# A change to a kernel

A Trainium2 kernel in raw Bass. Each change is traced through the code before it is run; then its result is given, and at the end why.

## The inputs

From the reference program:

~~~python
kernel_name = 'mk_flamingo_gated_d4_seqx_r8_96be85'
~~~

The reference program's inputs, by name, type and shape:

~~~text
x: float32 [4, 256, 256]
ctx_1024: float32 [4, 256, 128]
g_xattn: float32 [4]
g_ffn: float32 [4]
L0_xattn_Wq: float32 [128, 128]
L0_xattn_bq: float32 [128]
L0_xattn_Wk: float32 [128, 128]
L0_xattn_bk: float32 [128]
L0_ffn_gate_w: float32 [64, 256]
L0_ffn_w_gate: float32 [64, 256, 128]
L0_ffn_w_up: float32 [64, 256, 128]
L0_ffn_w_down: float32 [64, 128, 256]
L1_xattn_in_proj_w: float32 [256, 128]
L1_xattn_conv_w: float32 [256, 4]
L1_xattn_conv_b: float32 [256]
L1_xattn_x_proj_w: float32 [40, 256]
L1_xattn_dt_proj_w: float32 [256, 8]
L1_xattn_dt_proj_b: float32 [256]
L1_xattn_A_log: float32 [256, 16]
L1_xattn_D: float32 [256]
L1_ffn_A: float32 [64, 16, 256]
L1_ffn_B: float32 [64, 256, 16]
L1_ffn_W: float32 [256, 256]
L1_ffn_bias: float32 [256]
L2_xattn_Wq: float32 [256, 2048]
L2_xattn_Wk: float32 [128, 2048]
L2_xattn_Wv: float32 [128, 2048]
L2_xattn_Wo: float32 [2048, 256]
L2_xattn_gq: float32 [128]
L2_xattn_gk: float32 [128]
L2_ffn_Wr: float32 [8, 256]
L2_ffn_Wg: float32 [8, 176, 256]
L2_ffn_Wu: float32 [8, 176, 256]
L2_ffn_Wd: float32 [8, 256, 176]
L2_ffn_Wsg: float32 [352, 256]
L2_ffn_Wsu: float32 [352, 256]
L2_ffn_Wsd: float32 [256, 352]
L3_xattn_in_proj_w: float32 [256, 128]
L3_xattn_conv_w: float32 [256, 1, 4]
L3_xattn_conv_b: float32 [256]
L3_xattn_x_proj_w: float32 [40, 256]
L3_xattn_dt_proj_w: float32 [256, 8]
L3_xattn_dt_proj_b: float32 [256]
L3_xattn_A_log: float32 [256, 16]
L3_xattn_D: float32 [256]
L3_ffn_gate_w: float32 [32, 256]
L3_ffn_Wg: float32 [32, 256, 96]
L3_ffn_Wu: float32 [32, 256, 96]
L3_ffn_Wd: float32 [32, 96, 256]
L3_ffn_cWg: float32 [16, 256, 128]
L3_ffn_cWu: float32 [16, 256, 128]
L3_ffn_cWd: float32 [16, 128, 256]
~~~

## The kernel

This version passes the check below. Parts that the changes do not touch are left out, as marked.

~~~python
from contextlib import ExitStack
import concourse.bass as bass
from concourse import mybir
F32 = mybir.dt.float32
BF16 = mybir.dt.bfloat16
I32 = mybir.dt.int32
U32 = mybir.dt.uint32
ALU = mybir.AluOpType
ACT = mybir.ActivationFunctionType
AX_X = mybir.AxisListType.X
ds = bass.ds
P = 128
B, S, D = 4, 256, 256
C = 128
T = B * S
NT = T // P
HD = D // P
TPB = S // P
HALF = 512
# ... lines 20 to 24 left out
class Link:
    def __init__(self, eng, sem):
        self.eng, self.sem, self.base, self.i, self.per, self.n = eng, sem, 0, None, 0, 0
    def enter(self, i, per):
        self.i, self.per, self.n = i, per, 0
# ... lines 30 to 33 left out
    def __call__(self, ins):
        ins.then_inc(self.sem, 1)
        if self.i is None:
            self.base += 1
            self.eng.wait_ge(self.sem, self.base)
        else:
            self.n += 1
            self.eng.wait_ge(self.sem, self.i * self.per + (self.base + self.n))
def flamingo_kernel(nc, A, out):
    with ExitStack() as ctx:
        def sb(name, shape, dt=F32):
            return ctx.enter_context(nc.sbuf_tensor(name, shape, dt))
# ... lines 46 to 48 left out
        bank = [ctx.enter_context(nc.psum_tensor(f"bank{i}", [P, HALF], F32)) for i in range(8)]
# ... lines 50 to 57 left out
        rstd = sb("rstd", [P, NT])
# ... lines 59 to 62 left out
        def area(at, *shape):
            n = 1
            for k in shape:
                n *= k
            assert at + n <= ARENA, (at, n)
            v = arena[:, at:at + n]
            if len(shape) == 2:
                v = v.rearrange("p (a b) -> p a b", a=shape[0])
            elif len(shape) == 3:
                v = v.rearrange("p (a b c) -> p a b c", a=shape[0], b=shape[1])
            return v
# ... lines 74 to 80 left out
        gwT = sb("gwT", [P, HD, 64])
# ... lines 82 to 97 left out
        def prep_sp(sp):
# ... lines 99 to 105 left out
            sp.dma_start(gates[:, 0, :], A["g_xattn"].rearrange("(a n) -> a n", a=1).to_broadcast([P, LAYERS])).then_inc(s_ld_g, 16)
            sp.dma_start(gates[:, 1, :], A["g_ffn"].rearrange("(a n) -> a n", a=1).to_broadcast([P, LAYERS])).then_inc(s_ld_g, 16)
            ssm_loads_sp(sp)
        def prep_pool(pool):
            link = pool_link
            link(nc.gpsimd.memset(ident[:, :], 0.0))
            nc.gpsimd.affine_select(out=ident[:, :], in_=ident[:, :], compare_op=ALU.not_equal, fill=1.0, base=0,
                                    pattern=[[-1, P]], channel_multiplier=1).then_inc(s_const, 1)
            nc.gpsimd.memset(minus_half[:, :], -0.5).then_inc(s_const, 1)
        def prep_pe(pe, first, last_group):
            if first == 0:
                pe.wait_ge(s_const, 2)
            for n in range(first, last_group):
                blocks, dst = prep_groups[n]
# ... lines 120 to 125 left out
                if n == 4:
                    pe.wait_ge(s_center[0], 2)
                    pe.wait_ge(s_ld_ssm, 16 * 18)
                    pe.wait_ge(s_yT, NT // 2)
# ... lines 130 to 137 left out
        def prep_act(act, first, last_group):
            for n in range(first, last_group):
                blocks, dst = prep_groups[n]
                act.wait_ge(s_prep_t, n + 1)
                nc.scalar.copy(dst, bank[n % 2][0:dst.shape[0], 0:dst.shape[1]]).then_inc(s_prep, 1)
# ... lines 143 to 149 left out
        s_yT = sem("s_yT")
# ... lines 151 to 162 left out
        def norm_dve(dve, k):
            for j in range(NT // 2):
                dve.wait_ge(s_rstd, NT // 2 * k + j + 1)
                for i in (2 * j, 2 * j + 1):
                    nc.vector.tensor_scalar(y[:, i, :], x[:, i, :], moments[:, i, 0:1], rstd[:, i:i + 1],
                                            ALU.subtract, ALU.mult).then_inc(s_y, 1)
# ... lines 169 to 173 left out
        def norm_pe(pe, k, t, use=None):
            for j in range(NT // 2):
                pe.wait_ge(s_y, NT * k + 2 * j + 2)
                m = t * NT // 2 + j
                if m >= 2:
                    pe.wait_ge(s_yT, m - 1)
                for h in range(HD):
                    for i in range(2):
                        last = nc.tensor.transpose(bank[m % 2][:, (2 * h + i) * P:(2 * h + i + 1) * P],
                                                   y[:, 2 * j + i, h * P:(h + 1) * P], ident[:, :])
                last.then_inc(s_yT_t, 1)
                if use and j:
                    pe.wait_ge(s_yT, m)
                    use(j - 1)
            if use:
                pe.wait_ge(s_yT, (t + 1) * NT // 2)
                use(NT // 2 - 1)
        def centered_dve(dve, rows):
# ... lines 192 to 194 left out
            nc.vector.tensor_scalar(rows, rows, moments[0:n, 0, 0:1], None, ALU.subtract).then_inc(s_center[0], 1)
        def rows_turn_pe(pe, b, t, banks):
            m = t * NT // 2 + b
            if m >= 2:
                pe.wait_ge(s_yT, m - 1)
            for h in range(HD):
                for i in range(2):
                    last = nc.tensor.transpose(bank[banks[b % 2]][:, (2 * h + i) * P:(2 * h + i + 1) * P],
                                               x[:, 2 * b + i, h * P:(h + 1) * P], ident[:, :])
            last.then_inc(s_yT_t, 1)
        def rows_turn_act(act, b, t, banks):
            act.wait_ge(s_yT_t, t * NT // 2 + b + 1)
            nc.scalar.copy(yT[:, :, 2 * b * P:(2 * b + 2) * P],
                           bank[banks[b % 2]][:, :].rearrange("p (h n) -> p h n", h=HD)).then_inc(s_yT, 1)
        def pair_logits(to, width, weights):
            def use(j):
                for i in (2 * j, 2 * j + 1):
                    for h in range(HD):
                        use.last = nc.tensor.matmul(to[:, i * width:(i + 1) * width], yT[:, h, i * P:(i + 1) * P],
                                                    weights[:, h, :], start=(h == 0), stop=(h == HD - 1))
            return use
        def norm_act(act, t):
            for j in range(NT // 2):
                m = t * NT // 2 + j
                act.wait_ge(s_yT_t, m + 1)
                nc.scalar.copy(yT[:, :, 2 * j * P:(2 * j + 2) * P],
                               bank[m % 2][:, :].rearrange("p (h n) -> p h n", h=HD)).then_inc(s_yT, 1)
        SSM = ("L1_xattn_", "L3_xattn_")
        DI, DS, DR, DC = 256, 16, 8, 4
        HC = DI // P
        NB = 4
        GB = DS // NB
# ... lines 227 to 272 left out
        s_ssm_B = [sem(f"s_ssm_B{r}") for r in range(2)]
        s_ssm_C = [sem(f"s_ssm_C{r}") for r in range(2)]
# ... lines 275 to 295 left out
        def ssm_loads_sp(sp):
            for m, name in enumerate(SSM):
# ... lines 298 to 307 left out
                for dst, src in loads:
                    sp.dma_start(dst, src).then_inc(s_ld_ssm, 16)
            sp.dma_start(g_wr[:, :], A["L2_ffn_Wr"]).then_inc(s_ld_ssm, 16)
            sp.dma_start(e_gw[:, :], A["L3_ffn_gate_w"]).then_inc(s_ld_ssm, 16)
        def ssm_A_act(act):
            act.wait_ge(s_ld_ssm, 16 * 18)
            flat = ssm_A[:, :, :, :].rearrange("p m c n -> p (m c n)")
            act_link(nc.scalar.activation(flat, flat, ACT.Exp))
            nc.scalar.mul(flat, flat, -1.0).then_inc(s_A, 1)
# ... lines 317 to 337 left out
        def ssm_u_act(act, m):
            for c in range(HC):
                act.wait_ge(s_sp_v, HC * m + c + 1)
                nc.scalar.activation(ssm_u[:, c, :], ssm_v[:, c, :], ACT.Silu).then_inc(s_sp_u, 1)
# ... lines 342 to 347 left out
        def ssm_conv_dve(dve, m, c, taps):
            dve.wait_ge(s_sp_pad, 4 * m + 2 * c + 2)
            v = ssm_v[:, c, :].rearrange("p (b l) -> p b l", b=B)
            for k in taps:
                tap = ssm_pad[:, B * c:B * (c + 1), k:k + S]
                if k == 0:
                    dve_link(nc.vector.tensor_scalar(v, tap, conv_w[:, m, c, 0:1], ssm_par[:, 0, m, c:c + 1],
                                                     ALU.mult, ALU.add))
                else:
                    last = nc.vector.scalar_tensor_tensor(out=v, in0=tap, scalar=conv_w[:, m, c, k:k + 1], in1=v,
                                                          op0=ALU.mult, op1=ALU.add)
                    if k < DC - 1:
                        dve_link(last)
                    else:
                        last.then_inc(s_sp_v, 1)
# ... lines 363 to 380 left out
        def ssm_dt_act(act, m, c):
            nc.scalar.activation(ssm_y[:, m, :, c, :], ssm_u[:, c, :].rearrange("p (b l) -> p b l", b=B), ACT.Copy,
                                 scale=ssm_par[:, 2, m, c:c + 1])
            for h in range(2):
                cols = slice(h * HALF, (h + 1) * HALF)
                act.wait_ge(s_sp_dtp, 4 * m + 2 * c + h + 1)
                bias = ssm_par[:, 1, m, c:c + 1]
# ... lines 388 to 390 left out
                nc.scalar.activation(ssm_delta[:, c, cols], ssm_e[:, c, cols], ACT.Copy, bias=2.0).then_inc(s_sp_e, 1)
# ... lines 392 to 450 left out
        def ssm_row_sp(sp, m, b, g, k):
            dst, sems = ((ssm_B, s_ssm_B), (ssm_C, s_ssm_C))[k]
            src = bc_rows[m][ds(b, 1), k * DS + g * NB:k * DS + (g + 1) * NB, :].rearrange("a n l -> a (n l)")
            sp.dma_start(dst[:, g % 2, :], src.to_broadcast([P, NB * S])).then_inc(sems[g % 2], 16)
# ... lines 455 to 467 left out
        def ssm_in_product(dve, m, b, j):
# ... lines 469 to 471 left out
            dve.wait_ge(s_ssm_B[g % 2], turns * 16 + 16)
# ... lines 473 to 493 left out
        def ssm_hC(eng, ops, m, b, j):
# ... lines 495 to 498 left out
            eng.wait_ge(s_ssm_C[g % 2], turns * 16 + 16)
            if not (isinstance(b, int) and b == 0 and j < 2):
                eng.wait_ge((s_ssm_sum, s_ssm_red)[m], b * GB * HC + (j - 1))
# ... lines 502 to 531 left out
        def ssm_out_dve(dve, m, b):
            for c in range(HC):
                dve.wait_ge(s_ssm_red, b * GB * HC + (GB - 1) * HC + c + 1)
                row = ssm_y[:, m, ds(b, 1), c, :].rearrange("p a l -> p (a l)")
                nc.vector.tensor_tensor(row, row, ssm_acc[:, c, :], ALU.add).then_inc(s_ssm_red_y, 1)
        def ssm_sum_dve(dve, m, b):
            dve.wait_ge(s_ssm_sum, m * GROUPS + (b + 1) * GB * HC)
# ... lines 539 to 545 left out
        s_z_x = sem("s_z_x")
# ... lines 547 to 551 left out
        def gated_dve(dve, m, k):
# ... lines 553 to 558 left out
            for b in range(B + 1):
# ... lines 560 to 563 left out
                if b:
                    dve.wait_ge(s_z_t, m * B + b)
                    rows = x[:, TPB * (b - 1):TPB * b, :].rearrange("p a n -> p (a n)")
                    nc.vector.scalar_tensor_tensor(out=rows, in0=bank[b % 2][:, :], scalar=tanh_g[:, 0, 2 * m + 1:2 * m + 2],
                                                   in1=rows, op0=ALU.mult, op1=ALU.add).then_inc(s_z_x, 1)
                    norm_stats(dve, range(TPB * (b - 1), TPB * b), s_z_x, m * B + b)
        def gated_pe(pe, m, turned=None):
            for b in range(B):
                pe.wait_ge(s_z_prod, m * B + b + 1)
                if b >= 2:
                    pe.wait_ge(s_z_x, m * B + b - 1)
# ... lines 575 to 581 left out
        att_q = area(0, T)
        att_k = area(T, T)
        att_e = area(2 * T, 2, TPB, S)
        att_T = area(2 * T + 2 * TPB * S, 2, TPB, S)
# ... lines 586 to 597 left out
        s_l0_x = sem("s_l0_x")
        def l0x_pe(pe):
# ... lines 600 to 605 left out
            l0x_pe_energy(pe, 0)
            l0x_pe_energy(pe, 1)
            norm_pe(pe, 0, 0)
# ... lines 609 to 635 stand in the diff
                pe.wait_ge(s_l0_exp, TPB * (b - 1))
            for i in range(TPB):
                last = nc.tensor.matmul(energy[:, i * S:(i + 1) * S],
# ... lines 639 to 641 left out
        def l0x_pe_out(pe, b):
# ... lines 643 to 652 left out
            pe.wait_ge(s_yT, NT // 2)
            if b >= 2:
                pe.wait_ge(s_l0_x, b - 1)
# ... lines 656 to 661 left out
        def l0x_act(act):
            for w in range(2):
                for h in range(2):
                    act.wait_ge(s_l0_qkp, 2 * w + h + 1)
                    dst = (att_q, att_k)[w][:, h * HALF:(h + 1) * HALF]
                    nc.scalar.activation(dst, bank[2 + 2 * w + h][:, :], ACT.Identity,
                                         bias=bqk[:, w:w + 1]).then_inc(s_l0_qk, 1)
            norm_act(act, 0)
            for b in range(B):
# ... lines 671 to 673 left out
                for i in range(TPB):
                    nc.scalar.activation(att_e[:, b % 2, i, :], bank[2 + b % 2][:, i * S:(i + 1) * S], ACT.Exp,
                                         bias=att_top[:, b % 2, i:i + 1],
                                         accum_out=att_sum[:, b % 2, i:i + 1]).then_inc(s_l0_exp, 1)
                if b == 0:
                    prep_act(act, 4, len(prep_groups))
# ... lines 680 to 690 stand in the diff
                act.wait_ge(s_l0_out, b - 1)
            nc.scalar.copy(att_T[:, b % 2, :, :].rearrange("p a b -> p (a b)"), bank[4 + b % 2][:, :]).then_inc(s_l0_attT, 1)
        def l0x_dve(dve):
# ... lines 694 to 702 left out
            for b in range(B):
                dve.wait_ge(s_l0_energy, b + 1)
                if b >= 2:
# ... lines 706 to 718 stand in the diff
        def l0x_dve_add(dve, b):
            dve.wait_ge(s_l0_out, b + 1)
# ... lines 721 to 723 left out
            nc.vector.scalar_tensor_tensor(out=rows, in0=bank[b % 2][:, :], scalar=tanh_g[:, 0, 0:1], in1=rows,
                                           op0=ALU.mult, op1=ALU.add).then_inc(s_l0_x, 1)
            norm_stats(dve, range(TPB * b, TPB * (b + 1)), s_l0_x, b + 1)
        E0, K0, CAP, F0 = 64, 8, 128, 128
        PAIRS = E0 // 2
        RING, WRING, TURN = 4, 8, 8
# ... lines 730 to 736 stand in the diff
        f0_eq = area(at, K0, E0); at += K0 * E0
        F0_W = at
# ... lines 739 to 749 left out
        f0_more = area(F0_W, SUMS - 1, NT * D)
# ... lines 751 to 753 left out
        r_oc = arena[:, r_at:r_at + 2 * K0 * CAP].rearrange("p (r k c) -> p r k c", r=2, k=K0)
        r_eq = arena[:, r_at + 2 * K0 * CAP:r_at + 2 * K0 * (CAP + E0)].rearrange("p (r k e) -> p r k e", r=2, k=K0)
        f0_mask = sb("f0_mask", [P, NT, E0], BF16)
        tri = sb("tri", [P, P], BF16)
        ones_b = sb("ones_b", [P, P], BF16)
        iota_e = sb("iota_e", [P, E0])
        iota_c = sb("iota_c", [P, CAP])
        token_1 = sb("token_1", [P, NT])
        slots = sb("slots", [P, E0], I32)
        f0_top = sb("f0_top", [P, NT])
        f0_sum = sb("f0_sum", [P, NT])
        f0_w = sb("f0_w", [P, NT, K0])
        slot_w = sb("slot_w", [P, E0])
        put = sb("put", [P, E0], I32)
        slot_none = sb("slot_none", [P, E0])
        none_row = sb("none_row", [P, 1])
# ... lines 770 to 773 left out
        s_f0_logit = sem("s_f0_logit")
        s_f0_top = sem("s_f0_top")
# ... lines 776 to 799 left out
        s_f0_sum = [sem(f"s_f0_sum{a}") for a in range(SUMS)]
        def f0_added(eng, m):
            eng.wait_ge(s_f0_sum[m % SUMS], 16 * (m // SUMS + 1))
# ... lines 803 to 809 stand in the diff
        todo = [w for c in range(HC) for w in f0_work[c]] + [("group", q // TURN, q % TURN) for q in range(GROUPS)]
        cost = [(6.5, 6.9, 3.7)[w[2]] if w[0] == "dt" else 4.75 for w in todo]
# ... lines 812 to 820 left out
        def f0_const_pool(pool):
            nc.gpsimd.memset(f0_zero, 0.0).then_inc(s_f0_zero, 1)
            nc.gpsimd.iota(none_row[:, :], [[1, 1]], base=T + 1, channel_multiplier=1, allow_small_or_imprecise_dtypes=True)
            pool_link(nc.gpsimd.memset(tri[:, :], 1.0))
            nc.gpsimd.affine_select(out=tri[:, :], in_=tri[:, :], compare_op=ALU.is_gt, fill=0.0, base=0,
                                    pattern=[[1, P]], channel_multiplier=-1)
# ... lines 827 to 832 stand in the diff
            def load(n):
                for m, name in enumerate(("L0_ffn_w_gate", "L0_ffn_w_up", "L0_ffn_w_down")):
# ... lines 835 to 838 left out
                    sp.dma_start(f0_weight(m, n), src[:, ds(2 * n, 2), :]).then_inc(s_f0_w[n % WRING], 16)
            return load
# ... lines 841 to 849 stand in the diff
                load(n)
            sp.wait_ge(s_l0_x, B)
            sp.dma_start(f0_sums[0][0:T, :].rearrange("(i p) d -> p i d", p=P), x[:, :, :]).then_inc(s_f0_init, 16)
# ... lines 853 to 857 left out
            sp.dma_start(l1_bias[:, :], A["L1_ffn_bias"].rearrange("(a n) -> a n", a=1).to_broadcast([P, D])).then_inc(s_l1_ld, 16)
            sp.wait_ge(s_f0_init, 16)
            sp.wait_ge(s_f0_yrows, 16)
            sp.wait_ge(s_f0_logit, 1)
# ... lines 862 to 868 left out
            for n in range(PAIRS):
# ... lines 870 to 883 left out
                for b, j in f0_groups[n]:
                    g = b * GB + j // HC + 2
                    if j % HC == HC - 1 and g < B * GB:
                        ssm_load_sp(sp, 0, g // GB, g % GB)
            for m in range(E0 - SUMS, E0):
                f0_added(sp, m)
            sp.wait_ge(s_f0_d, PAIRS)
            for b in range(B):
                tiles = slice(TPB * b, TPB * (b + 1))
                for a, rows in enumerate(f0_sums[0:2]):
                    dst = x if a == 0 else f0_more[:, a - 1, :].rearrange("p (i d) -> p i d", d=D)
                    sp.dma_start(dst[:, tiles, :], rows[0:T, :].rearrange("(i p) d -> p i d", p=P)[:, tiles, :]
                                 ).then_inc(s_f0_more[b], 16)
        def f0_pool(pool):
            pool.wait_ge(s_f0_slots, 1)
            pool.wait_ge(s_f0_yrows, 16)
            def gather(n):
                if n >= RING:
                    pool.wait_ge(s_f0_T, n - RING + 1)
                for e in range(2):
                    nc.gpsimd.indirect_dma_start(
                        out=f0_xg[:, n % RING, e, :], out_offset=None, in_=y_rows,
                        in_offset=bass.IndirectOffsetOnAxis(ap=slots[:, 2 * n + e:2 * n + e + 1], axis=0),
                        oob_is_err=True).then_inc(s_f0_xg[n % RING], 16)
            def scatter(n):
                pool.wait_ge(s_f0_ye, n + 1)
                if n == 0:
                    pool.wait_ge(s_f0_clear, 16 * CLEARS)
                    pool.wait_ge(s_f0_init, 16)
                for e in range(2):
                    m = 2 * n + e
                    if m >= SUMS:
                        f0_added(pool, m - SUMS)
                    nc.gpsimd.indirect_dma_start(
                        out=f0_sums[m % SUMS], out_offset=bass.IndirectOffsetOnAxis(ap=put[:, m:m + 1], axis=0),
                        in_=f0_ye[:, n % RING, e * D:(e + 1) * D], in_offset=None, oob_is_err=True, compute_op=ALU.add).then_inc(s_f0_sum[m % SUMS], 16)
            LATE = RING + 2
            for n in range(PAIRS + LATE):
                if n < PAIRS:
                    gather(n)
# ... lines 924 to 929 stand in the diff
            for i in range(NT):
                for j in range(i + 1):
                    last = nc.tensor.matmul(bank[3][:, i * E0:(i + 1) * E0], tri[:, :] if j == i else ones_b[:, :],
                                            f0_mask[:, j, :], start=(j == 0), stop=(j == i))
            last.then_inc(s_f0_rank, 1)
            for i in range(NT):
                pe.wait_ge(s_f0_rhs, i + 1)
                pe.wait_ge(s_f0_oc, i + 1)
                for k in range(K0):
                    last = nc.tensor.matmul(bank[2][:, 0:2 * E0], r_oc[:, i % 2, k, :], r_rhs[:, i % 2, k, :],
# ... lines 940 to 983 left out
                        ssm_pe(pe, 0, b, j)
            down(*args(PAIRS - 1))
# ... lines 986 to 998 stand in the diff
            for i in range(NT):
                act.wait_ge(s_f0_eq, i + 1)
                if i >= 2:
                    act.wait_ge(s_f0_place, i - 1)
                nc.scalar.activation(r_rhs[:, i % 2, :, 0:E0], r_eq[:, i % 2, :, :], ACT.Copy, scale=token_1[:, i:i + 1])
                for k in range(K0):
                    last = nc.scalar.activation(r_rhs[:, i % 2, k, E0:2 * E0], r_eq[:, i % 2, k, :], ACT.Copy,
                                                scale=f0_w[:, i, k:k + 1])
# ... lines 1007 to 1012 left out
            def silu(n, r, m):
# ... lines 1014 to 1016 left out
                nc.scalar.activation(f0_sg[:, m, :], bank[2 + m][:, 0:2 * P], ACT.Tanh,
                                     scale=0.5).then_inc(s_f0_sg, 1)
            def evict(n, r, m):
# ... lines 1020 to 1023 left out
                for e in range(2):
                    last = nc.scalar.activation(f0_ye[:, r, e * D:(e + 1) * D], bank[4 + m][:, e * D:(e + 1) * D], ACT.Copy,
                                                scale=slot_w[:, 2 * n + e:2 * n + e + 1])
                last.then_inc(s_f0_ye, 1)
            act.wait_ge(s_f0_clear, 16 * CLEARS)
# ... lines 1029 to 1039 left out
        def f0_more_act(act):
            for m in range(E0 - SUMS, E0):
                f0_added(act, m)
            for b in range(B):
                tiles = slice(TPB * b, TPB * (b + 1))
                more = f0_more[:, SUMS - 2, :].rearrange("p (i d) -> p i d", d=D)
                rows = f0_sums[SUMS - 1][0:T, :].rearrange("(i p) d -> p i d", p=P)
                nc.scalar.dma_start(more[:, tiles, :], rows[:, tiles, :]).then_inc(s_f0_more[b], 16)
# ... lines 1048 to 1058 stand in the diff
                                             f0_sum[:, :].unsqueeze(2).to_broadcast([P, NT, E0]), ALU.mult))
            for i in range(NT):
                last = nc.vector.max(f0_w[:, i, :], f0_prob[:, i, :])
# ... lines 1062 to 1072 left out
            dve.wait_ge(s_f0_clear, 16 * CLEARS)
            for i in range(NT):
                if i >= 2:
                    dve.wait_ge(s_f0_rhs, i - 1)
                nc.vector.tensor_tensor(r_eq[:, i % 2, :, :], iota_e[:, :].unsqueeze(1).to_broadcast([P, K0, E0]),
                                        f0_if[:, i, :].unsqueeze(2).to_broadcast([P, K0, E0]),
                                        ALU.is_equal).then_inc(s_f0_eq, 1)
                dve.wait_ge(s_f0_eq, i + 1)
                dve_link(nc.vector.tensor_tensor(
                    prod, r_eq[:, i % 2, :, :], bank[3][:, i * E0:(i + 1) * E0].unsqueeze(1).to_broadcast([P, K0, E0]),
                    ALU.mult))
                dve_link(nc.vector.tensor_reduce(f0_pos[:, i, :], prod, AX_X, ALU.add))
                if i >= 2:
                    dve.wait_ge(s_f0_place, i - 1)
                nc.vector.tensor_tensor(r_oc[:, i % 2, :, :], iota_c[:, :].unsqueeze(1).to_broadcast([P, K0, CAP]),
                                        f0_pos[:, i, :].unsqueeze(2).to_broadcast([P, K0, CAP]),
                                        ALU.is_equal).then_inc(s_f0_oc, 1)
            dve.wait_ge(s_f0_place, NT)
            dve_link(nc.vector.tensor_scalar(slots[:, :], bank[2][:, 0:E0], 1.0, 0.0, ALU.subtract, ALU.max))
            dve.sem_inc(s_f0_slots, 1)
            dve.wait_ge(s_f0_const, 1)
            dve_link(nc.vector.tensor_scalar(slot_none[:, :], bank[2][:, 0:E0], 0.0, none_row[:, 0:1], ALU.is_equal, ALU.mult))
            nc.vector.scalar_tensor_tensor(out=put[:, :], in0=bank[2][:, 0:E0], scalar=-1.0, in1=slot_none[:, :],
                                           op0=ALU.add, op1=ALU.add)
            dve_link(nc.vector.tensor_scalar(slot_w[:, :], bank[2][:, E0:2 * E0], tanh_g[:, 1, 0:1], None, ALU.mult))
# ... lines 1098 to 1120 left out
            for b in range(B):
                dve.wait_ge(s_f0_more[b], 16 * SUMS)
                rows = x[:, TPB * b:TPB * (b + 1), :].rearrange("p a n -> p (a n)")
                more = f0_more[:, :, TPB * b * D:TPB * (b + 1) * D]
                dve_link(nc.vector.tensor_tensor(rows, rows, more[:, 0, :], ALU.add))
                nc.vector.tensor_tensor(rows, rows, more[:, 1, :], ALU.add).then_inc(s_f0_x, 1)
# ... lines 1127 to 1173 left out
        def turn_pe(pe, groups, banks, written, copied, loads={}):
            for n, (blocks, dst) in enumerate(groups):
                if n in loads:
                    (loaded, base), count = loads[n]
                    pe.wait_ge(loaded, base + count)
# ... lines 1179 to 1186 left out
        def turn_act(act, groups, banks, written, copied):
            for n, (blocks, dst) in enumerate(groups):
                act.wait_ge(written[0], written[1] + n + 1)
                nc.scalar.copy(dst, bank[banks[n % 2]][0:dst.shape[0], 0:dst.shape[1]]).then_inc(copied[0], 1)
# ... lines 1191 to 1193 left out
        def l1_prep_act(act):
            for n, (blocks, dst) in enumerate(l1_groups):
                act.wait_ge(s_l1_pt, n + 1)
                scaled = 4 <= n < 8
                nc.scalar.activation(dst, bank[(2, 3)[n % 2]][0:dst.shape[0], 0:dst.shape[1]], ACT.Copy,
                                     scale=1.0 / (K1 * K1) if scaled else 1.0).then_inc(s_l1_prep, 1)
        def l1_pe(pe):
            norm_pe(pe, 3, 2)
            pe.wait_ge(s_yT, 3 * NT // 2)
# ... lines 1203 to 1215 left out
            for i in range(NT):
                dst = bank[i % 2][:, 0:D]
# ... lines 1218 to 1254 left out
        def l1_dve(dve):
            V = nc.vector
            dve.wait_ge(s_z_x, B)
            norm_dve(dve, 3)
            def choose(i):
# ... lines 1260 to 1275 left out
                V.tensor_reduce(l1_v[:, i % 2, :], l1_mv.rearrange("p (a r) -> p r a", r=R1), AX_X, ALU.add).then_inc(s_l1_v, 1)
# ... lines 1277 to 1402 left out
        def x_pe(pe):
# ... lines 1404 to 1522 left out
            pe.wait_ge(s_yT, 4 * NT // 2)
# ... lines 1524 to 1534 left out
        def x_act(act):
# ... lines 1536 to 1541 left out
            def keys_squares(g, r, n):
                act.wait_ge(s_x_Kc, 2 * g + n + 1)
                after(act, s_x_kve, g)
                for t in range(4 * n, 4 * n + 4):
                    last = nc.scalar.activation(x_ksq[:, t, :], x_k[:, NT * r + t, :], ACT.Square,
                                                accum_out=x_kss[:, t:t + 1])
# ... lines 1548 to 1560 left out
            def wv_wo_copy(g, r):
                act.wait_ge(s_x_M, g + 1)
                after(act, s_x_wo, 4 * g - 4)
                nc.scalar.activation(x_M[:, r, :], bank[1][:, 0:D], ACT.Copy,
                                     scale=tanh_g[:, 0, 2:3]).then_inc(s_x_Mc[0], 1)
            def keys_turn_copy(g, r):
                if isinstance(g, int) and g == 0:
                    act.wait_ge(s_x_gqk, 1)
                for n in range(2):
                    act.wait_ge(s_x_kt, 2 * g + n + 1)
                    after(act, s_x_S, 4 * g - 4)
                    nc.scalar.activation(x_kT[:, r, n * HALF:(n + 1) * HALF], bank[n][:, :], ACT.Copy,
                                         scale=x_gqk[:, 0:1]).then_inc(s_x_kTc, 1)
# ... lines 1574 to 1599 left out
            def step(i, k, b, first=False):
# ... lines 1601 to 1605 left out
                for t in range(TPB):
                    last = nc.scalar.activation(x_P[:, b % 2, t * S:(t + 1) * S], bank[4 + b % 2][:, t * S:(t + 1) * S], ACT.Exp,
                                                bias=x_nb[:, b % 2, t:t + 1], scale=x_rq[:, k % 2, TPB * b + t:TPB * b + t + 1],
                                                accum_out=x_sum[:, b, t:t + 1])
# ... lines 1610 to 1624 left out
        def x_dve(dve):
# ... lines 1626 to 1653 left out
            def step(i, k, b, ago=2):
# ... lines 1655 to 1661 left out
                V.tensor_reduce(x_top[:, par, :], bank[4 + par][:, :].rearrange("p (t n) -> p t n", t=TPB), AX_X, ALU.max,
                                negate=True).then_inc(s_x_top, 1)
# ... lines 1664 to 1750 left out
        def wait(eng, signal, value):
            eng.wait_ge(signal[0], signal[1] + value)
# ... lines 1753 to 1865 left out
        def g_pe(pe):
            wait(pe, s_g_prep, 3)
            logits = pair_logits(bank[6], E2, g_wrT)
            norm_pe(pe, 5, 4, logits)
            logits.last.then_inc(s_g_logit[0], 1)
# ... lines 1871 to 1932 left out
        def g_dve(dve):
# ... lines 1934 to 1937 left out
            logits = bank[6][:, 0:NT * E2].rearrange("p (i e) -> p i e", i=NT)
            dve_link(V.tensor_reduce(g_top[:, :], logits, AX_X, ALU.max))
            V.tensor_tensor(g_p[:, :, :], logits, g_top[:, :].unsqueeze(2).to_broadcast([P, NT, E2]),
                            ALU.subtract).then_inc(s_g_top[0], 1)
# ... lines 1942 to 1995 left out
        E3, F3, K3, GROUP3 = 32, 96, 4, 2
        E3S, F3S, SMALL = E3 // GROUP3, 128, 0.05
        TILES = T * K3 // P + E3
        RUN = (T * K3 - E3) // P + E3
        assert TILES == E0 and F3S == P and RUN < TILES
        at = 0
        e_w = arena[:, at:at + E3 * HD * 2 * F3].rearrange(
            "p (e h n) -> p e h n", e=E3, h=HD); at += E3 * HD * 2 * F3
        e_cw = arena[:, at:at + E3S * HD * 2 * F3S].rearrange("p (e h n) -> p e h n", e=E3S, h=HD); at += E3S * HD * 2 * F3S
# ... lines 2005 to 2011 stand in the diff
        e_xgT = scan_y[:, 4 * D:8 * D].rearrange("p (r n) -> p r n", r=4)
        e_sg = scan_y[:, 8 * D:10 * D].rearrange("p (r n) -> p r n", r=2)
        e_h = scan_y[:, 10 * D:12 * D].rearrange("p (r n) -> p r n", r=2)
        e_hT = scan_y[:, 12 * D:14 * D].rearrange("p (r n) -> p r n", r=2)
        e_ye = ctxT[:, :].rearrange("p (r n) -> p r n", r=4)
        e_eq = yT[:, 0, :].rearrange("p (i k e) -> p i k e", i=NT, k=K3)
        e_eq2 = yT[:, 1, :].rearrange("p (i k e) -> p i k e", i=NT, k=K3)
# ... lines 2019 to 2025 left out
        e_wk = sb("e_wk", [P, NT, K3])
        e_wsum = sb("e_wsum", [P, NT])
        e_locf = sb("e_locf", [P, NT, K3])
        e_loc = sb("e_loc", [P, NT, K3], I32)
        e_low = sb("e_low", [P, NT, K3], I32)
# ... lines 2031 to 2035 left out
        e_tabf = e_sig[:, :, :].rearrange("p i e -> p (i e)")[0:1, 0:TILES]
        e_tab = sb("e_tab", [1, TILES], I32)
        s_e_new = sem("s_e_new")
        s_e_tab_ready = sem("s_e_tab")
        s_center, s_e_tab = (s_e_tab_ready, 0), (s_e_tab_ready, 2)
        s_e_pad = sem("s_e_pad")
# ... lines 2042 to 2048 stand in the diff
        e_oc = scan_y[:, 0:2 * K3 * P].rearrange("p (r k c) -> p r k c", r=2, k=K3)
        e_ot = scan_y[:, 4 * D:4 * D + 2 * K3 * E0].rearrange("p (r k t) -> p r k t", r=2, k=K3)
        e_rhs = scan_y[:, 6 * D:6 * D + 4 * K3 * E0].rearrange("p (r k t) -> p r k t", r=2, k=K3)
        s_e_xg = [(s, 2 * 16 * PAIRS // RING) for s in s_f0_xg] + [(sem(f"s_e_xg{r}"), 0) for r in range(4, XR)]
        s_e_T, s_e_xgT, s_e_gu, s_e_sg, s_e_mul, s_e_Ht, s_e_d, s_e_ye = (
            (s, PAIRS) for s in (s_f0_T, s_f0_xgT, s_f0_gu, s_f0_sg, s_f0_h, s_f0_act, s_f0_d, s_f0_ye))
        s_e_hTc = (s_x_O, H * B)
        s_e_st = [(sem(f"s_e_st{r}"), 0) for r in range(4)]
# ... lines 2057 to 2062 stand in the diff
            for w, kind in enumerate("gu"):
                src = A["L3_ffn_" + name + kind].rearrange("e (h p) i -> p h e i", p=P)
                for h in range(HD):
                    sp.dma_start(dst[:, first:last, h, w * n:(w + 1) * n], src[:, h, first:last, :]).then_inc(s_e_ld[0], 16)
# ... lines 2067 to 2069 left out
            sp.dma_start(e_cwd, A["L3_ffn_cWd"].rearrange("e i n -> i e n")).then_inc(s_e_ld[0], 16)
            e_load_sp(sp, e_cw, F3S, "cW", E_EARLY, E3S)
        def e_sp(sp):
# ... lines 2073 to 2102 stand in the diff
                    if t >= XR:
                        wait(pool, s_e_T, t - XR + 1)
                    nc.gpsimd.indirect_dma_start(
                        out=e_xg[:, t % XR, :], out_offset=None, in_=y_rows,
                        in_offset=bass.IndirectOffsetOnAxis(ap=slots[:, t:t + 1], axis=0),
                        oob_is_err=True).then_inc(s_e_xg[t % XR][0], 16)
                if t >= LATE:
                    scatter(t - LATE)
        def e_route_pe(pe):
            logits = pair_logits(bank[2], E3, e_gwT)
            def rows_turn(b):
                pe.wait_ge(s_z_x, B + b + 1)
                rows_turn_pe(pe, b, 5, (3, 4))
                if b:
                    rows_logits(b - 1)
            def rows_logits(b):
                pe.wait_ge(s_yT, 5 * NT // 2 + b + 1)
                logits(b)
            gated_pe(pe, 1, rows_turn)
            rows_turn(B - 1)
            rows_logits(B - 1)
            logits.last.then_inc(s_e_logit[0], 1)
# ... lines 2125 to 2132 left out
            for i in range(NT):
                wait(pe, s_e_rhs, i + 1)
                wait(pe, s_e_oc, i + 1)
                for k in range(K3):
                    last = nc.tensor.matmul(bank[5][:, 0:2 * TILES], e_oc[:, i % 2, k, :], e_rhs[:, i % 2, k, :],
                                            start=(i == 0 and k == 0), stop=(i == NT - 1 and k == K3 - 1))
# ... lines 2139 to 2213 left out
        def e_act(act):
            for b in range(B):
                rows_turn_act(act, b, 5, (3, 4))
            wait(act, s_e_top, 1)
            nc.scalar.activation(e_sig[:, :, :], e_pos[:, :, :], ACT.Exp, scale=-1.0).then_inc(s_e_exp[0], 1)
            act.wait_ge(s_e_new, 1)
            nc.scalar.activation(e_p[:, :, :], e_p[:, :, :], ACT.Exp).then_inc(s_e_exp[0], 1)
            for i in range(NT):
# ... lines 2222 to 2228 stand in the diff
                last.then_inc(s_e_rhs[0], 1)
            wait(act, s_e_ld, 16 * EL)
            flat = e_cwd.rearrange("p c n -> p (c n)")
# ... lines 2232 to 2256 left out
        def e_dve(dve):
            V = nc.vector
            dve.wait_ge(s_z_x, 2 * B)
            norm_dve(dve, 7)
            wait(dve, s_e_logit, 1)
            V.tensor_tensor(e_pos[:, :, :], bank[2][:, 0:NT * E3].rearrange("p (i e) -> p i e", i=NT),
                            rstd[:, :].unsqueeze(2).to_broadcast([P, NT, E3]), ALU.mult).then_inc(s_e_top[0], 1)
            wait(dve, s_e_top, 1)
            dve_link(V.tensor_reduce(e_top[:, :], e_pos[:, :, :], AX_X, ALU.max))
            V.tensor_tensor(e_p[:, :, :], e_pos[:, :, :], e_top[:, :].unsqueeze(2).to_broadcast([P, NT, E3]),
                            ALU.subtract).then_inc(s_e_new, 1)
# ... lines 2268 to 2292 left out
            dve_link(V.scalar_tensor_tensor(out=e_wk[:, :, :], in0=e_wk[:, :, :], scalar=tanh_g[:, 1, 3:4],
                                            in1=e_wsum[:, :].unsqueeze(2).to_broadcast([P, NT, K3]), op0=ALU.mult, op1=ALU.mult))
            wait(dve, s_e_rank, 1)
            dve_link(V.tensor_scalar(e_tot[:, :], bank[4][:, 0:E3], 1.0 / P, None, ALU.mult))
            dve_link(V.tensor_tensor(e_ge[:, :, :], e_tot[:, :].unsqueeze(2).to_broadcast([P, E3, NT]),
                                     iota_e[:, 0:NT].unsqueeze(1).to_broadcast([P, E3, NT]), ALU.is_gt))
            V.memset(e_base[:, :], 1.0)
            dve_link(V.tensor_reduce(e_tiles[:, :], e_ge[:, :, :], AX_X, ALU.add))
            dve_link(V.tensor_tensor_scan(e_cum[:, :], e_base[:, :], e_tiles[:, :], 0.0, ALU.mult, ALU.add))
            dve_link(V.tensor_tensor(e_base[:, :], e_cum[:, :], e_tiles[:, :], ALU.subtract))
            dve_link(V.tensor_scalar(e_base[:, :], e_base[:, :], float(P), None, ALU.mult))
            dve_link(V.tensor_tensor(e_pos[:, :, :], bank[3][:, 0:NT * E3].rearrange("p (i e) -> p i e", i=NT),
                                     e_base[:, :].unsqueeze(1).to_broadcast([P, NT, E3]), ALU.add))
            for i in range(NT):
                last = V.tensor_tensor(e_eq2[:, i, :, :], e_eq[:, i, :, :],
                                       e_pos[:, i, :].unsqueeze(1).to_broadcast([P, K3, E3]), ALU.mult)
            dve_link(last)
            dve_link(V.tensor_reduce(e_locf[:, :, :], e_eq2, AX_X, ALU.add))
            dve_link(V.tensor_copy(e_loc[:, :, :], e_locf[:, :, :]))
            dve_link(V.tensor_scalar(e_low[:, :, :], e_loc[:, :, :], P - 1, None, ALU.bitwise_and))
            dve_link(V.tensor_scalar(e_loc[:, :, :], e_loc[:, :, :], P.bit_length() - 1, None, ALU.logical_shift_right))
# ... lines 2314 to 2316 left out
            def tile_experts(part):
                if part == 0:
                    dve_link(V.tensor_tensor(row, iota_e[0:1, 0:TILES].unsqueeze(2).to_broadcast([1, TILES, E3]),
                                             e_cum[0:1, :].unsqueeze(1).to_broadcast([1, TILES, E3]), ALU.is_ge))
                elif part == 1:
                    dve_link(V.tensor_reduce(e_tabf, row, AX_X, ALU.add))
# ... lines 2323 to 2328 left out
            for i in range(NT):
                if i in (2, 4, 6):
                    tile_experts(i // 2 - 1)
                if i >= 2:
                    wait(dve, s_e_rhs, i - 1)
# ... lines 2334 to 2345 stand in the diff
            dve.sem_inc(s_e_slots[0], 1)
            def mult(t, r):
# ... lines 2348 to 2351 left out
            def evict(t, r, turns):
                wait(dve, s_e_d, t + 1)
                if not (static(t) and t < 4):
                    wait(dve, s_e_st[r], turns * 16)
                V.tensor_scalar(e_ye[:, r, :], bank[6 + r % 2][:, 0:D], slot_w[:, ds(t, 1)], None, ALU.mult).then_inc(s_e_ye[0], 1)
            def step(t, k, turns):
                if not (static(t) and t >= RUN):
                    mult(t, k % 4)
# ... lines 2360 to 2377 stand in the diff
        def _(sp):
            prep_sp(sp)
# ... lines 2380 to 2402 left out
        def _(act):
# ... lines 2404 to 2410 left out
            ssm_u_act(act, 1)
# ... lines 2412 to 2462 left out
~~~

## The check

Each version is built for the chip and then run in the instruction-level simulator with its race detector on. The run must end, and the outputs must be finite and agree with the reference within bounds. A version can fail by a data race, a semaphore race, a deadlock, NaN or inf, wrong values, a read of memory that it has not written, or a refusal by the build. The simulator fills memory that was never written with NaN and refuses most reads of bytes that still belong to an earlier tile.

## Change 1, to the kernel above

~~~diff
--- before.py
+++ after.py
@@ -609,27 +609,12 @@
             prep_pe(pe, 4, len(prep_groups))
             ssm_in_pe(pe, 0)
             pe.wait_ge(s_sp_pad, 4)
-            logits = pair_logits(bank[2], E0, gwT)
-            def rows_turn(b):
-                pe.wait_ge(s_l0_x, b + 1)
-                rows_turn_pe(pe, b, 1, (6, 7))
-            def rows_logits(b):
-                pe.wait_ge(s_yT, NT // 2 + b + 1)
-                logits(b)
             for b in range(B):
                 if b >= 2:
                     l0x_pe_energy(pe, b)
                 if b >= 1:
                     l0x_pe_out(pe, b - 1)
-                if b >= 2:
-                    rows_turn(b - 2)
             l0x_pe_out(pe, B - 1)
-            rows_turn(B - 2)
-            for b in range(B - 1):
-                rows_logits(b)
-            rows_turn(B - 1)
-            rows_logits(B - 1)
-            logits.last.then_inc(s_f0_logit, 1)
         def l0x_pe_energy(pe, b):
             energy = bank[2 + b % 2]
             if b >= 2:
@@ -680,11 +665,9 @@
                     ssm_in_act(act, 0)
                 if b >= 1:
                     l0x_act_turn(act, b - 1)
-                if b >= 2:
-                    rows_turn_act(act, b - 2, 1, (6, 7))
             l0x_act_turn(act, B - 1)
-            for b in range(B - 2, B):
-                rows_turn_act(act, b, 1, (6, 7))
+            ssm_u_act(act, 0)
+            ssm_A_act(act)
         def l0x_act_turn(act, b):
             act.wait_ge(s_l0_attTp, b + 1)
             if b >= 2:
@@ -706,13 +689,13 @@
                     dve.wait_ge(s_l0_exp, TPB * (b - 1))
                 nc.vector.tensor_reduce(att_top[:, b % 2, :], bank[2 + b % 2][:, :].rearrange("p (i n) -> p i n", i=TPB),
                                         AX_X, ALU.max, negate=True).then_inc(s_l0_top, 1)
-                ssm_conv_dve(dve, 0, 0, (b,))
                 dve.wait_ge(s_l0_exp, TPB * (b + 1))
                 dve_link(nc.vector.reciprocal(att_inv[:, b % 2, :], att_sum[:, b % 2, :]))
                 for i in range(TPB):
                     last = nc.vector.tensor_scalar(att_e[:, b % 2, i, :], att_e[:, b % 2, i, :],
                                                    att_inv[:, b % 2, i:i + 1], None, ALU.mult)
                 last.then_inc(s_l0_att, 1)
+                ssm_conv_dve(dve, 0, b // 2, range(2 * (b % 2), 2 * (b % 2) + 2))
                 if b >= 1:
                     l0x_dve_add(dve, b - 1)
             l0x_dve_add(dve, B - 1)
@@ -730,7 +713,7 @@
         y_rows = nc.dram_tensor("y_rows", [T, D], F32, kind="Internal").ap()
         SUMS = 3
         f0_sums = [nc.dram_tensor(f"f0_sums{e}", [T + CAP, D], F32, kind="Internal").ap() for e in range(SUMS)]
-        e_sums = [nc.dram_tensor(f"e_sums{e}", [T + CAP, D], F32, kind="Internal").ap() for e in range(2)]
+        e_rows = nc.dram_tensor("e_rows", [4 * T + CAP, D], F32, kind="Internal").ap()
         at = 0
         f0_prob = area(at, NT, E0); at += NT * E0
         f0_left = area(at, NT, E0); at += NT * E0
@@ -803,7 +786,7 @@
         s_f0_zero = sem("s_f0_zero")
         s_f0_init = sem("s_f0_init")
         s_f0_clear = sem("s_f0_clear")
-        CLEARS = 8
+        CLEARS = 5
         s_f0_more = [sem(f"s_f0_more{b}") for b in range(B)]
         s_f0_x = sem("s_f0_x")
         f0_work = [[("dt", c, part) for part in range(3)] for c in range(HC)]
@@ -827,6 +810,9 @@
             nc.gpsimd.memset(ones_b[:, :], 1.0)
             nc.gpsimd.iota(iota_e[:, :], [[1, E0]], base=0, channel_multiplier=0, allow_small_or_imprecise_dtypes=True)
             nc.gpsimd.iota(iota_c[:, :], [[1, CAP]], base=0, channel_multiplier=0, allow_small_or_imprecise_dtypes=True)
+            nc.gpsimd.iota(e_tok[:, :, :], [[P * K3, NT], [1, K3]], base=1, channel_multiplier=K3,
+                           allow_small_or_imprecise_dtypes=True)
+            nc.gpsimd.iota(e_none[:, :], [[1, 1]], base=K3 * T + 1, channel_multiplier=1, allow_small_or_imprecise_dtypes=True)
             nc.gpsimd.iota(token_1[:, :], [[P, NT]], base=1, channel_multiplier=1,
                            allow_small_or_imprecise_dtypes=True).then_inc(s_f0_const, 1)
         def f0_weights_sp(sp):
@@ -841,9 +827,9 @@
         def f0_sp(sp):
             load = f0_weights_sp(sp)
             sp.wait_ge(s_f0_zero, 1)
-            for rows in f0_sums[1:] + e_sums[1:]:
+            for rows in f0_sums[1:]:
                 sp.dma_start(rows[0:T, :].rearrange("(i p) d -> p i d", p=P), f0_zero).then_inc(s_f0_clear, 16)
-            for rows in f0_sums + e_sums:
+            for rows in f0_sums:
                 sp.dma_start(rows[T:T + CAP, :], f0_zero[:, 0, :]).then_inc(s_f0_clear, 16)
             sp.wait_ge(s_l0_out, B)
             for n in range(RING):
@@ -924,6 +910,9 @@
                 if n >= LATE:
                     scatter(n - LATE)
         def f0_pe(pe):
+            logits = pair_logits(bank[2], E0, gwT)
+            norm_pe(pe, 1, 1, logits)
+            logits.last.then_inc(s_f0_logit, 1)
             ssm_dt_pe(pe, 0)
             pe.wait_ge(s_f0_mask, 1)
             pe.wait_ge(s_f0_const, 1)
@@ -986,13 +975,12 @@
             for b, j in f0_groups[PAIRS - 1]:
                 ssm_pe(pe, 0, b, j)
         def f0_act_eng(act):
+            norm_act(act, 1)
             act.wait_ge(s_f0_top, 1)
             for i in range(NT):
                 last = nc.scalar.activation(f0_prob[:, i, :], bank[2][:, i * E0:(i + 1) * E0], ACT.Exp,
-                                            bias=f0_top[:, i:i + 1], scale=rstd[:, i:i + 1], accum_out=f0_sum[:, i:i + 1])
+                                            bias=f0_top[:, i:i + 1], accum_out=f0_sum[:, i:i + 1])
             last.then_inc(s_f0_exp, 1)
-            ssm_A_act(act)
-            ssm_u_act(act, 0)
             ssm_dbl_act(act, 0)
             for c in range(HC):
                 ssm_dt_act(act, 0, c)
@@ -1048,11 +1036,9 @@
         def f0_dve(dve):
             dve.wait_ge(s_l0_x, B)
             norm_dve(dve, 1)
-            ssm_conv_dve(dve, 0, 1, range(DC))
             dve.wait_ge(s_f0_logit, 1)
-            dve_link(nc.vector.tensor_reduce(f0_top[:, :], bank[2][:, :].rearrange("p (i e) -> p i e", i=NT), AX_X, ALU.max,
-                                             negate=True))
-            nc.vector.tensor_tensor(f0_top[:, :], f0_top[:, :], rstd[:, :], ALU.mult).then_inc(s_f0_top, 1)
+            nc.vector.tensor_reduce(f0_top[:, :], bank[2][:, :].rearrange("p (i e) -> p i e", i=NT), AX_X, ALU.max,
+                                    negate=True).then_inc(s_f0_top, 1)
             dve.wait_ge(s_f0_exp, 1)
             dve_link(nc.vector.reciprocal(f0_sum[:, :], f0_sum[:, :]))
             dve_link(nc.vector.tensor_tensor(f0_prob[:, :, :], f0_prob[:, :, :],
@@ -2005,7 +1991,7 @@
         e_wd = area(at, E3, D); at += E3 * D
         e_cwd = area(at, E3S, D); at += E3S * D
         assert at <= ARENA
-        e_more = area(0, NT, D)
+        e_more = area(0, NT, K3, D)
         XR = 8
         e_xg = y
         scan_y = ssm_y[:, :, :, :, :].rearrange("p m b c l -> p (m b c l)")
@@ -2042,7 +2028,6 @@
         s_e_logit, s_e_top, s_e_exp, s_e_mask, s_e_rank = (
             (s, 1) for s in (s_f0_logit, s_f0_top, s_f0_exp, s_f0_mask, s_f0_rank))
         s_e_yrows, s_e_slots = (s_f0_yrows, 16), (s_f0_slots, 2)
-        s_e_init = (s_f0_init, 16)
         s_e_ot, s_e_rhs, s_e_oc, s_e_place = (s_f0_eq, NT), (s_f0_rhs, NT), (s_f0_oc, NT), (s_f0_place, NT)
         e_lowf = sb("e_lowf", [P, NT, K3])
         e_hif = sb("e_hif", [P, NT, K3])
@@ -2057,6 +2042,8 @@
         s_e_ld = (s_x_w[0], 16 * H // 2)
         s_e_more = [(s, 16 * SUMS) for s in s_f0_more]
         s_e_x = (s_f0_x, B)
+        e_tok = sb("e_tok", [P, NT, K3])
+        e_none = sb("e_none", [P, 1])
         EL = 14
         E_EARLY = -(-(SSM_AT - E3 * HD * 2 * F3) // (HD * 2 * F3S))
         def e_load_sp(sp, dst, n, name, first, last):
@@ -2073,30 +2060,22 @@
             wait(sp, s_g_x, 4)
             e_load_sp(sp, e_w, F3, "W", 0, E3)
             e_load_sp(sp, e_cw, F3S, "cW", 0, E_EARLY)
-            sp.wait_ge(s_z_x, 2 * B)
-            sp.dma_start(e_sums[0][0:T, :].rearrange("(i p) d -> p i d", p=P), x[:, :, :]).then_inc(s_e_init[0], 16)
             sp.wait_ge(s_y, 8 * NT)
             sp.dma_start(y_rows.rearrange("(i p) d -> p i d", p=P), y[:, :, :]).then_inc(s_e_yrows[0], 16)
             for r in range(4):
                 wait(sp, s_e_st[r], 16 * len(range(r, RUN, 4)))
-            for b in range(B):
-                tiles = slice(TPB * b, TPB * (b + 1))
-                for dst, rows in ((x, e_sums[0]), (e_more, e_sums[1])):
-                    sp.dma_start(dst[:, tiles, :], rows[0:T, :].rearrange("(i p) d -> p i d", p=P)[:, tiles, :]
-                                 ).then_inc(s_e_more[b][0], 16)
+            for i in range(NT):
+                sp.dma_start(e_more[:, i, :, :], e_rows[i * P * K3:(i + 1) * P * K3, :].rearrange("(p k) d -> p k d", k=K3)
+                             ).then_inc(s_e_more[i // TPB][0], 16)
         def e_pool(pool):
             norm_pool(pool, 7)
             wait(pool, s_e_slots, 1)
             wait(pool, s_e_yrows, 16)
             def scatter(t):
                 wait(pool, s_e_ye, t + 1)
-                if t >= 2:
-                    wait(pool, s_e_st[(t - 2) % 4], 16 * ((t - 2) // 4 + 1))
-                if t == 0:
-                    wait(pool, s_e_init, 16)
                 nc.gpsimd.indirect_dma_start(
-                    out=e_sums[t % 2], out_offset=bass.IndirectOffsetOnAxis(ap=put[:, t:t + 1], axis=0),
-                    in_=e_ye[:, t % 4, :], in_offset=None, oob_is_err=True, compute_op=ALU.add).then_inc(s_e_st[t % 4][0], 16)
+                    out=e_rows, out_offset=bass.IndirectOffsetOnAxis(ap=put[:, t:t + 1], axis=0),
+                    in_=e_ye[:, t % 4, :], in_offset=None, oob_is_err=True).then_inc(s_e_st[t % 4][0], 16)
             LATE = XR + 3
             for t in range(RUN + LATE):
                 if t < RUN:
@@ -2222,7 +2201,6 @@
                 wait(act, s_e_ot, i + 1)
                 if i >= 2:
                     wait(act, s_e_place, i - 1)
-                nc.scalar.activation(e_rhs[:, i % 2, :, 0:TILES], e_ot[:, i % 2, :, :], ACT.Copy, scale=token_1[:, i:i + 1])
                 for k in range(K3):
                     last = nc.scalar.activation(e_rhs[:, i % 2, k, TILES:2 * TILES], e_ot[:, i % 2, k, :], ACT.Copy,
                                                 scale=e_wk[:, i, k:k + 1])
@@ -2334,12 +2312,16 @@
                     wait(dve, s_e_place, i - 1)
                 V.tensor_tensor(e_ot[:, i % 2, :, :], iota_e[:, 0:TILES].unsqueeze(1).to_broadcast([P, K3, TILES]),
                                 e_hif[:, i, :].unsqueeze(2).to_broadcast([P, K3, TILES]), ALU.is_equal).then_inc(s_e_ot[0], 1)
+                wait(dve, s_e_ot, i + 1)
+                V.tensor_tensor(e_rhs[:, i % 2, :, 0:TILES], e_ot[:, i % 2, :, :],
+                                e_tok[:, i, :].unsqueeze(2).to_broadcast([P, K3, TILES]), ALU.mult)
                 V.tensor_tensor(e_oc[:, i % 2, :, :], iota_c[:, :].unsqueeze(1).to_broadcast([P, K3, P]),
                                 e_lowf[:, i, :].unsqueeze(2).to_broadcast([P, K3, P]), ALU.is_equal).then_inc(s_e_oc[0], 1)
             wait(dve, s_e_place, NT)
-            dve_link(V.tensor_scalar(slots[:, :], bank[5][:, 0:TILES], 1.0, 0.0, ALU.subtract, ALU.max))
+            dve_link(V.tensor_scalar(put[:, :], bank[5][:, 0:TILES], 1.0, 0.0, ALU.subtract, ALU.max))
+            dve_link(V.tensor_scalar(slots[:, :], put[:, :], K3.bit_length() - 1, None, ALU.logical_shift_right))
             dve.sem_inc(s_e_slots[0], 1)
-            dve_link(V.tensor_scalar(slot_none[:, :], bank[5][:, 0:TILES], 0.0, none_row[:, 0:1], ALU.is_equal, ALU.mult))
+            dve_link(V.tensor_scalar(slot_none[:, :], bank[5][:, 0:TILES], 0.0, e_none[:, 0:1], ALU.is_equal, ALU.mult))
             V.scalar_tensor_tensor(out=put[:, :], in0=bank[5][:, 0:TILES], scalar=-1.0, in1=slot_none[:, :],
                                    op0=ALU.add, op1=ALU.add)
             dve_link(V.tensor_copy(slot_w[:, :], bank[5][:, TILES:2 * TILES]))
@@ -2360,18 +2342,19 @@
                 if not (static(t) and t < 2):
                     evict(t - 2, (k - 2) % 4, turns * (XR // 4) + (k - 2) // 4)
             e_steps(dve, step)
-            for b in range(B):
-                wait(dve, s_e_more[b], 32)
-                rows = x[:, TPB * b:TPB * (b + 1), :].rearrange("p a n -> p (a n)")
-                more = e_more[:, TPB * b:TPB * (b + 1), :].rearrange("p a n -> p (a n)")
-                V.tensor_tensor(rows, rows, more, ALU.add).then_inc(s_e_x[0], 1)
+            for i in range(NT):
+                wait(dve, s_e_more[i // TPB], 16 * (i % TPB + 1))
+                four = e_more[:, i, :, :]
+                dve_link(V.tensor_tensor(four[:, 0:2, :], four[:, 0:2, :], four[:, 2:4, :], ALU.add))
+                dve_link(V.tensor_tensor(four[:, 0, :], four[:, 0, :], four[:, 1, :], ALU.add))
+                V.tensor_tensor(x[:, i, :], x[:, i, :], four[:, 0, :], ALU.add).then_inc(s_e_x[0], 1)
         s_out = sem("s_out")
         def store_sp(sp):
             rows = out.rearrange("b (h p) d -> p (b h) d", p=P)
-            for b in range(B):
-                wait(sp, s_e_x, b + 1)
-                sp.dma_start(rows[:, TPB * b:TPB * (b + 1), :], x[:, TPB * b:TPB * (b + 1), :]).then_inc(s_out, 16)
-            sp.wait_ge(s_out, 16 * B)
+            for i in range(NT):
+                wait(sp, s_e_x, i + 1)
+                sp.dma_start(rows[:, i, :], x[:, i, :]).then_inc(s_out, 16)
+            sp.wait_ge(s_out, 16 * NT)
         dve_link, pool_link, act_link = Link(nc.vector, s_dve), Link(nc.gpsimd, s_pool), Link(nc.scalar, s_act)
         block = ctx.enter_context(nc.Block())
         @block.sync
~~~

### Trace

1. Hunks in order.
- `l0x_pe`: rows_turn and rows_logits removed (banks 6, 7, logits in bank 2).
- `l0x_act`: rows_turn_act removed; `ssm_u_act(act, 0)` and `ssm_A_act(act)` moved in.
- `l0x_dve`: convolution split is now c = b//2 with two taps per trip.
- DRAM: `e_sums` replaced by `e_rows` [4224, 256].
- `CLEARS` 8 to 5.
- Pool constants: `e_tok` and `e_none` iotas.
- `f0_sp`: clears of e_sums dropped.
- `f0_pe`/`f0_act_eng`/`f0_dve`: norm_pe(1, 1), norm_act(1), rstd factors gone.
- `e_more`: [NT, K3, D].
- `s_e_init` gone; `e_tok`, `e_none` allocated.
- `e_sp`/`e_pool`: plain scatter into e_rows, no wait on older scatters, eight loads on `s_e_more[i // TPB]`.
- `e_act`/`e_dve`: the token half of e_rhs moves to DVE; slots are derived from put by a shift.
- Tail: per-tile adds and eight stores.

2. Convolution. b=0: c=0, taps 0,1. b=1: c=0, taps 2,3, increment s_sp_v to 1. b=2: c=1, taps 0,1. b=3: taps 2,3, s_sp_v to 2. The c=1 wait is s_sp_pad 4. ACT runs `ssm_in_act` in its b=0 trip, and of DVE's loop that trip needs only s_l0_top, which DVE signals before the convolution. PE has already passed ssm_in_pe when DVE comes to the c=1 wait. There is no cycle. Taps 0..2 each pass through dve_link, so the in-place v is ordered. `ssm_u_act(act, 0)` waits s_sp_v 1 and 2, both met by DVE trip b=3 without any later ACT work.

3. Does norm_pe(pe, 1, 1) collide in banks 0/1 with the attention result? m runs 4..7, banks 0,1,0,1. The first wait is s_y >= 8+2. DVE reaches norm_dve(1) only after `dve.wait_ge(s_l0_x, B)`, so every read of banks 0/1 by l0x_dve_add is complete. s_yT_t and s_yT each still receive four increments for t=1, as rows_turn gave. Bank 2 logits: energy for b=2 was read by ACT before s_l0_att, on which the b=2 output depends. It closes there.

4. Values of the router. y is (x-mean)*rstd, so logits carry rstd already; both the top and the exp scale drop it together. f0_top is a negated maximum with s_f0_top incremented on the reduce. The softmax agrees.

5. CLEARS. f0_sums[1:] gives 2, all f0_sums give 3, total 5. The waits of `16 * CLEARS` match and the count is complete.

6. New constants. e_tok = 1 + 512i + 4p + k, that is 4*token + k + 1. e_none = 4097 + p. Both iotas precede the token_1 iota, whose increment is s_f0_const. Pool cores each work on their own partitions and completion joins all cores in order; DVE waits s_f0_const long before e_dve. The two tiles add 128 and 4 bytes per partition before padding; the total is not printed.

7. e_rhs. ACT writes columns TILES..2*TILES, DVE writes 0..TILES. For i=2 DVE first waits s_e_place i-1=1, so PE has finished reading slot 0. `wait(dve, s_e_ot, i + 1)` covers its read of e_ot. PE waits s_e_rhs and s_e_oc; the latter is incremented by the DVE instruction after the product, and VectorE is strict FIFO. PE therefore has both halves.

8. put and slots. An occupied slot gives put = 4*token+k; shifting by K3.bit_length()-1 = 2 gives token. An empty slot gives put 0, slot 0, a legal gather row. Afterwards an empty slot gives put = -1 + 4097 + p = 4096+p, maximum 4223, within 4224 rows. Operands are int32 in SBUF for the shift. In bounds.

9. Are all rows read from e_rows written? RUN = (4096-32)//128 + 32 = 63 tiles, the bound on the sum of ceilings. Each (token, k) holds exactly one slot, so rows 0..4095 are written once each. The SP waits on all four s_e_st at 16*len(range(r, 63, 4)) before loading. Coverage is full.

10. Are scatters ordered with each other? Scatter t waits only s_e_ye t+1. The removed wait on s_e_st (t-2) leaves t and t+1 in flight. Real rows are disjoint. Empty slots are not: partition p of any padded tile writes row 4096+p. With 63*128 = 8064 slots for 4096 rows, several tiles pad the same p. Evict of t+4 waits s_e_st of t, but nothing orders t and t+1. The Trainium skill's DMA page says two DMAs on one engine are not ordered. These rows are never read, so values do not suffer, but it is an unordered write pair on DRAM.

11. e_more range: 8*4*256 = 8192 elements from 0, inside e_w's 12288. e_w reads are finished once every scatter is complete, since e_ye follows e_d. Safe.

12. The loads and their waits. SP issues i=0 and i=1 back to back, both `.then_inc(s_e_more[i // TPB][0], 16)` on s_f0_more[0]. Its base is 16*SUMS = 48. DVE for i=0 executes `wait(dve, s_e_more[0], 16)`, threshold 64, while the final value is 80. Can 64 be reached without load 0 complete? Each load spans 128 partitions, so k=16 engines each post +1. If load 0 has landed on 15 engines and load 1 on one, the value is 64. The DMA page names exactly this: two DMAs in flight on one semaphore, where an intermediate count says nothing about which has landed. No SP wait separates the two issues. The previous code waited 32, the whole total. For i=1 threshold 80 is the full count and is sound. Trips i=2, 4, 6 repeat the fault on the other semaphores.

13. Consequence: DVE may then add four[:, 0:2] of tile 0 before its bytes land, reading old e_w data. The store side is sound: s_e_x is raised by DVE in order, and s_out is waited at 16*NT, its total.

14. Weighing. Routing, banks, counts and bounds hold. Two unordered places remain: the padding rows of e_rows (step 10), and the intermediate wait on a semaphore shared by two DMAs in flight (step 12). The padding overlap depends on data-held row numbers and harms no value; the shared wait is static and breaks the stated completion rule in four trips. If the simulator orders DMAs of one queue, neither would be reported. The forecast is a semaphore race at the s_e_more wait, with a data race on e_rows as the runner-up.

Verdict before the run: it fails with a semaphore race (chance of passing: 36 in 100).

### Result

The version failed with a data race.

~~~text
RaceCondition: Single-core race (core 0)
WRITE(e_rows) without proper synchronization with prior op WRITE(e_rows) that updates s_e_st1 to 16, but this WRITE only waited on s_e_st1 >= 0. Both are SDMA packets (numbered per (queue, engine) ring, over the whole run, in the order their producers registered them): prior is packet #142 on SWDGE queue 0 (qPoolDynamic) engine 0; current is packet #146 on SWDGE queue 0 (qPoolDynamic) engine 0: same ring (engine 0), but no packet from #142 up to (not including) #146 carries DMB or WB, and a bit on the later packet itself orders nothing before it. Remedy: DMB or WB on the earlier packet (or one [cut]
Prior Instruction I-1746 :  PL DMACopy out=[dt.float32@e_rows_set:[[256, 4224], [1, 256]]] in=[dt.float32@ctxT_set+256:[[1024, 128], [1, 256]], dt.int32@put_set+1:[[64, 128], [1, 1]], R[Pool_last_index_1744]] queue=qPoolDynamic mode=Copy oob_is_err=True cce_op=AluOpType.bypass single_packet=False ant_dge_precooked=False  update:S[s_e_st1]+=16
Current Instruction I-1762 :  PL DMACopy out=[dt.float32@e_rows_set:[[256, 4224], [1, 256]]] in=[dt.float32@ctxT_set+768:[[1024, 128], [1, 256]], dt.int32@put_set+3:[[64, 128], [1, 1]], R[Pool_last_index_1760]] queue=qPoolDynamic mode=Copy oob_is_err=True cce_op=AluOpType.bypass single_packet=False ant_dge_precooked=False  update:S[s_e_st3]+=16
~~~

## Trying a fix

Step 10 found it: I-1746 is scatter 1 (`s_e_st1`, `put` column 1), I-1762 scatter 3 (`s_e_st3`), sharing padding rows of `e_rows`; the message is cut at its remedy. Padding rows must differ per tile, keeping scatters unwaited. Step 12's partial `s_e_more` wait needs the full count.

~~~diff
--- before.py
+++ after.py
@@ -714,5 +714,5 @@
         SUMS = 3
         f0_sums = [nc.dram_tensor(f"f0_sums{e}", [T + CAP, D], F32, kind="Internal").ap() for e in range(SUMS)]
-        e_rows = nc.dram_tensor("e_rows", [4 * T + CAP, D], F32, kind="Internal").ap()
+        e_rows = nc.dram_tensor("e_rows", [4 * T + E0 * CAP, D], F32, kind="Internal").ap()
         at = 0
         f0_prob = area(at, NT, E0); at += NT * E0
@@ -2322,5 +2322,7 @@
             dve_link(V.tensor_scalar(slots[:, :], put[:, :], K3.bit_length() - 1, None, ALU.logical_shift_right))
             dve.sem_inc(s_e_slots[0], 1)
-            dve_link(V.tensor_scalar(slot_none[:, :], bank[5][:, 0:TILES], 0.0, e_none[:, 0:1], ALU.is_equal, ALU.mult))
+            dve_link(V.tensor_scalar(slot_none[:, :], iota_e[:, 0:TILES], float(P), e_none[:, 0:1], ALU.mult, ALU.add))
+            dve_link(V.scalar_tensor_tensor(out=slot_none[:, :], in0=bank[5][:, 0:TILES], scalar=0.0, in1=slot_none[:, :],
+                                            op0=ALU.is_equal, op1=ALU.mult))
             V.scalar_tensor_tensor(out=put[:, :], in0=bank[5][:, 0:TILES], scalar=-1.0, in1=slot_none[:, :],
                                    op0=ALU.add, op1=ALU.add)
@@ -2344,5 +2346,5 @@
             e_steps(dve, step)
             for i in range(NT):
-                wait(dve, s_e_more[i // TPB], 16 * (i % TPB + 1))
+                wait(dve, s_e_more[i // TPB], 16 * TPB)
                 four = e_more[:, i, :, :]
                 dve_link(V.tensor_tensor(four[:, 0:2, :], four[:, 0:2, :], four[:, 2:4, :], ALU.add))
~~~

An empty slot of tile t and partition p now goes to row 4096 + 128t + p, at most 12287 of 12288 rows, so no two scatters share a row; occupied rows were already distinct. Waiting for 32 covers both loads of a pair. No SBUF is added, one linked DVE instruction is, and the DRAM tensor grows by 8064 rows. The risk is a later fault in the tail that the race hid, which weighs little. Chance of passing: 82 in 100.

The patched version passed the check.

The run confirms that the check passes with separate padding rows and full-count waits on `s_e_more`; the patched version was not run on a chip. The row edits cure the reported race and keep the scatters overlapped, at the price of 8064 more DRAM rows. The full-count wait gives up starting a pair's first tile before its second load has landed. No run tested that edit alone, so step 12's fault is not proven by one.

## Why change 1 failed

Two DMAs that write one row need an order between them, and neither a shared ring nor a shared queue gives it: the Trainium skill's page "DMA: Bandwidth & Descriptors" says that two DMAs through one engine are not ordered.

Before the change, `wait(pool, s_e_st[(t - 2) % 4], ...)` supplied that order, since `e_sums[t % 2]` alternated and scatter t-2 was the last one into the same tensor.

On a chip this overlap would harm no value: the loads read only rows 0 to 4095. The deciding rule is the message's: unordered writes to one row are a race even if the row is never read.

The trace in hindsight. Step 10 reached the cause, but step 14 ranked it below the shared semaphore: "The padding overlap depends on data-held row numbers and harms no value". The code gave enough to rank it first: 63*128 - 4096 = 3968 empty slots over 128 partitions, on average 31 tiles per partition. The scatters also run before any load that feeds the `s_e_more` wait, so the write race is met earlier.

Step 10 named only t and t+1 as unordered. The wait on `s_e_st[r]` in `evict` orders a scatter after t-4 and older and leaves distances 1, 2 and 3 open; the reported pair is at distance 2.

Step 12's fault, `wait(dve, s_e_more[i // TPB], 16 * (i % TPB + 1))` on two loads in flight, rests on the DMA page's rule for shared semaphores. No run showed it: the failing run stopped earlier, and the patched version already waits for the full `16 * TPB`.

To carry over. When a change removes waits between indirect scatters because the real rows are disjoint, compute the rows that empty slots get and compare them across every pair of scatters still in flight. Rank a write race by when it is met, even where the rows are never read.
